# A change to a kernel

A Trainium2 kernel in raw Bass. Each change is traced through the code before it is run; then its result is given, and at the end why.

## The inputs

From the reference program:

~~~python
kernel_name = 'mk_flamingo_gated_d2_seqx_r8_d88a8e'
~~~

The reference program's inputs, by name, type and shape:

~~~text
x: float32 [4, 256, 256]
ctx_1024: float32 [4, 256, 128]
mask_BxS2_bf1: bool [4, 256]
g_xattn: float32 [2]
g_ffn: float32 [2]
L0_xattn_in_proj_w: float32 [256, 128]
L0_xattn_conv_w: float32 [256, 1, 4]
L0_xattn_conv_b: float32 [256]
L0_xattn_x_proj_w: float32 [40, 256]
L0_xattn_dt_proj_w: float32 [256, 8]
L0_xattn_dt_proj_b: float32 [256]
L0_xattn_A_log: float32 [256, 16]
L0_xattn_D: float32 [256]
L0_ffn_c_fc: float32 [256, 1024]
L0_ffn_c_proj: float32 [256, 1024]
L1_xattn_Wq: float32 [256, 2048]
L1_xattn_Wk: float32 [128, 1024]
L1_xattn_Wv: float32 [128, 1024]
L1_xattn_Wo: float32 [2048, 256]
L1_ffn_gate_w: float32 [64, 256]
L1_ffn_w_gate: float32 [64, 256, 128]
L1_ffn_w_up: float32 [64, 256, 128]
L1_ffn_w_down: float32 [64, 128, 256]
~~~

## The kernel

This version passes the check below. Parts that the changes do not touch are left out, as marked.

~~~python
from contextlib import ExitStack
import concourse.bass as bass
from concourse import mybir
F32 = mybir.dt.float32
BF16 = mybir.dt.bfloat16
U32 = mybir.dt.uint32
U8 = mybir.dt.uint8
ALU = mybir.AluOpType
ACT = mybir.ActivationFunctionType
AX = mybir.AxisListType
P = 128
NB, L, DM = 4, 256, 256
NT = NB * L // P
T = NB * L
DC = 128
ND = 2
NST, NTAP, RANK = 16, 4, 8
NPROJ = RANK + 2 * NST
HID = 1024
NH, NKV, HD = 16, 8, 128
NE, TOPK, CAP, FE = 64, 8, 128, 128
REC = DM + 2 * TOPK + 1
EPS = 1e-5
# ... lines 24 to 27 left out
WCOLS = NSLOT * SLOTW
KVCOL = WCOLS - 2 * NKV * T
def wait(eng, sem, value):
# ... lines 31 to 37 stand in the diff
            for lag, fn in stages:
                t = s - lag
                if 0 <= t < count:
                    fn(t, t % unroll, t // unroll, t)
# ... lines 42 to 48 stand in the diff
                for base in range(head, end, 1)[:unroll]:
                    for lag, fn in stages:
                        r = (base - lag) % unroll
                        fn(i * unroll + (base - lag), r, i + (base - lag - r) // unroll, base - lag)
        at = end
    straight(range(count, count + depth))
def flamingo_kernel(
    nc, x, ctx_tokens, mask, g_xattn, g_ffn, in_proj_w, conv_w, conv_b, x_proj_w, dt_proj_w, dt_proj_b,
    A_log, D_skip, c_fc, c_proj, Wq, Wk, Wv, Wo, gate_w, w_gate, w_up, w_down, out,
):
    stack = ExitStack()
    with stack:
        sem = lambda name: stack.enter_context(nc.semaphore(name))
        sbuf = lambda name, shape, dt=F32: stack.enter_context(nc.sbuf_tensor(name, shape, dt))
        NREC = NE * CAP
        xg_dram = nc.dram_tensor("dispatched", [NREC + T * TOPK, REC], F32, kind="Internal").ap()
        yk_dram = nc.dram_tensor("expert_out", [T * TOPK + NREC, DM], F32, kind="Internal").ap()
        ident = sbuf("ident", [P, P])
        identb = sbuf("identb", [P, P], BF16)
        tri = sbuf("tri", [P, P])
        ones = sbuf("ones", [P, P])
        iota_e = sbuf("iota_e", [P, NE])
# ... lines 71 to 76 stand in the diff
        xres = sbuf("xres", [P, NT, DM])
        gateT = sbuf("gateT", [P, ND, NE])
        weights = sbuf("weights", [P, WCOLS])
        kT = weights[:, KVCOL:KVCOL + NKV * T].rearrange("p (j t) -> p j t", j=NKV)
        vS = weights[:, KVCOL + NKV * T:WCOLS].rearrange("p (s c) -> p s c", s=NT)
        NTMP = 23000
        NTAIL = 2700
        tmp = sbuf("tmp", [P, NTMP])
        def carver(area, size):
            at = [0]
# ... lines 87 to 94 left out
        v2 = lambda ap, a: ap.rearrange("p (a b) -> p a b", a=a)
# ... lines 96 to 156 left out
        stf, mvf, rsf, sml, wsc = ft(16), ft(8), ft(4), ft(16), ft(16)
        tail = carver(tmp[:, NTMP - NTAIL:NTMP], NTAIL)
        xT = v2(tail(ND * T), ND)
# ... lines 160 to 192 stand in the diff
        hh = v2(ra(2 * FE), 2)
        hT = v2(ra(2 * CAP), 2)
        ysb = v2(ra(8 * DM), 8)
        wsl = v2(ra(8), 8)
        msc = v2(ra(8 * 2), 8)
        junk = v2(ra(2 * 16), 2)
        row = v2(ra(8, U32), 8)
        yall = v2(weights[:, 0:4 * TOPK * DM], 4)
        ysum = v2(ra(2 * DM), 2)
        initrec = sbuf("initrec", [P, REC])
        zeros = sbuf("zeros", [P, 1024])
        ps = stack.enter_context(nc.psum_tensor("ps", [P, 8 * 512], F32))
        bank = lambda k, n=1: ps[:, 512 * k:512 * (k + n)]
# ... lines 206 to 212 stand in the diff
        ctxT_ps, smallT_ps, ctxT_sb, smallT_sb = sem("ctxT_ps"), sem("smallT_ps"), sem("ctxT_sb"), sem("smallT_sb")
        xin_ps, upad_sb, conv_done, u_sb = sem("xin_ps"), sem("upad_sb"), sem("conv_done"), sem("u_sb")
        xdbl_ps, xdbl_sb, split_done, stacked = sem("xdbl_ps"), sem("xdbl_sb"), sem("split_done"), sem("stacked")
# ... lines 216 to 223 left out
        dve_chain, pool_chain = sem("dve_chain"), sem("pool_chain")
# ... lines 225 to 234 left out
        mask_done = sem("mask_done")
        q_ps, q_sb, vb_done = sem("q_ps"), sem("q_sb"), sem("vb_done")
        s_ps, smax_done, nm_done, exp_done, rc_done = (sem("s_ps"), sem("smax_done"), sem("nm_done"),
                                                       sem("exp_done"), sem("rc_done"))
# ... lines 239 to 249 stand in the diff
        xgT_ps, xgT_sb, gu_ps, sil_done, h_done = (sem("xgT_ps"), sem("xgT_sb"), sem("gu_ps"), sem("sil_done"),
                                                   sem("h_done"))
        hT_ps, hT_sb, yd_ps, ysb_done = sem("hT_ps"), sem("hT_sb"), sem("yd_ps"), sem("ysb_done")
        msc1, msc2, msc3, row_done = sem("msc1"), sem("msc2"), sem("msc3"), sem("row_done")
        scatter_go = sem("scatter_go")
# ... lines 255 to 261 stand in the diff
            sp.dma_start(in_n, in_proj_w.rearrange("(e p) c -> p e c", p=P)).then_inc(ld_ctx, 16)
            sp.dma_start(xres[:, :, :], x.rearrange("b (h p) d -> p (b h) d", p=P)).then_inc(ld_x, 16)
            sp.dma_start(xp_n[0:NPROJ, :], x_proj_w).then_inc(ld_small, 16)
            sp.dma_start(dtp_n, dt_proj_w.rearrange("(e p) r -> p e r", p=P)).then_inc(ld_small, 16)
            sp.dma_start(gate_n[0:NE, :], gate_w).then_inc(ld_small, 16)
# ... lines 267 to 271 left out
            sp.wait_ge(consts, NCONST)
            sp.wait_ge(pool_chain, 6)
            sp.dma_start(xg_dram[0:NREC, :].rearrange("(e c) f -> c e f", c=CAP),
                         initrec[:, :].unsqueeze(1).to_broadcast([P, NE, REC])).then_inc(init_done, 16)
            ykz = yk_dram[0:T * TOPK, :].rearrange("(p i r) d -> p i (r d)", p=P, r=4)
            sp.dma_start(ykz, zeros[:, :].unsqueeze(1).to_broadcast([P, T * TOPK // P // 4, 4 * DM])
                         ).then_inc(init_done, 16)
            sp.wait_ge(kv_sb, 32)
            sp.wait_ge(conv_done, 2)
            for w, src in enumerate((c_fc, c_proj)):
                sp.dma_start(v2(wraw[:, w], ND), src.rearrange("(c p) h -> p c h", p=P)).then_inc(ld_mlp, 16)
            def load_experts(e, slot, signal):
                dst = weights[:, bass.ds(slot * SLOTW, 2 * SLOTW)]
                gu = dst[:, 0:4 * DM].rearrange("p (w g f) -> p w g f", g=2, f=FE)
                for g, w in enumerate((w_gate, w_up)):
                    sp.dma_start(gu[:, :, g, :], w[bass.ds(e, 2)].rearrange("a (c p) f -> p (a c) f", p=P)
# ... lines 288 to 318 stand in the diff
            sp.wait_ge(init_done, 32)
            sp.wait_ge(dispatched, 16 * NT * TOPK)
            def load_xg(t, r, q, low):
# ... lines 322 to 326 left out
                src = xg_dram[bass.ds(t * CAP, 2 * CAP), :].rearrange("(a p) f -> p a f", p=P)
                sp.dma_start(xg[:, r:r + 2, :], src).then_inc(xg_ld[r // 2], 16)
# ... lines 329 to 351 left out
        def _(pool):
# ... lines 353 to 375 left out
            pool.memset(sel.bitcast(F32), 0.0).then_inc(pool_chain, 1)
            for n in range(3):
                pool.wait_ge(pool_chain, 2 + n)
                pool.affine_select(out=selv, in_=selv, compare_op=ALU.not_equal, fill=1.0,
                                   base=-(RANK + n * NPROJ), pattern=[[-1, 2 * NST], [0, P]],
                                   channel_multiplier=1).then_inc(pool_chain, 1)
            pool.wait_ge(pool_chain, 5)
            pool.wait_ge(u_sb, 2)
            for e in range(ND):
                pool.memset(dA[:, e].rearrange("p (b l) -> p b l", b=NB)[:, :, 0:1], 0.0).then_inc(sel_done, 1)
            pool.memset(ones[:, :], 1.0).then_inc(consts, 1)
            pool.memset(tri[:, :], 1.0).then_inc(consts, 1)
            pool.wait_ge(consts, 8)
            pool.affine_select(out=tri[:, :], in_=tri[:, :], compare_op=ALU.is_gt, fill=0.0, base=0,
                               pattern=[[1, P]], channel_multiplier=-1).then_inc(consts, 1)
            io = dict(allow_small_or_imprecise_dtypes=True)
# ... lines 392 to 397 stand in the diff
            pool.memset(initrec[:, DM + TOPK:REC - 1], 0.0).then_inc(consts, 1)
            pool.memset(initrec[:, REC - 1:REC], -1.0).then_inc(consts, 1)
            pool.memset(zeros[:, :], 0.0).then_inc(pool_chain, 1)
            pool.wait_ge(pool_chain, 6)
            def prods(t, r, q, low):
                for e in range(ND):
# ... lines 404 to 407 left out
                    wait(pool, prod_used, m - 1 if low > 0 or e > 0 else 0)
                    pool.tensor_tensor(prod[:, e], hst[:, e], csb[:, r], ALU.mult).then_inc(prod_done, 1)
            run_steps(pool, NST, 2, [(0, prods)])
            def rstd(src, dst, stats, tmp_count, signal, t):
                pool.wait_ge(stats, t + 1)
                pool.tensor_scalar(dst, src, EPS, None, ALU.add).then_inc(pool_chain, 1)
                tmp_count[0] += 1
                pool.wait_ge(pool_chain, tmp_count[0])
                pool.tensor_tensor(dst, dst, nhalf[:, 0:1], ALU.pow).then_inc(signal, 1)
            chain = [6]
            for s in range(NT + 6):
                if s < NT:
# ... lines 420 to 422 left out
                    rstd(mvf[:, 2 * r + 1:2 * r + 2], rsf[:, r:r + 1], st_done, chain, rstd_done, s)
                if 0 <= s - 2 < NT:
                    t, r = s - 2, (s - 2) % 2
                    pool.wait_ge(relu_done, t + 1)
                    wait(pool, qf_done, t - 1)
                    pool.tensor_tensor(sq[:, r], rl[:, r], rl[:, r], ALU.mult).then_inc(sq_done, 1)
                if 0 <= s - 5 < NT:
                    t, r = s - 5, (s - 5) % 2
# ... lines 431 to 475 stand in the diff
                pool.wait_ge(ysb_done, t + 1)
                pool.sem_inc(scatter_go, 1)
                pool.indirect_dma_start(yk_dram, bass.IndirectOffsetOnAxis(row[:, r], 0), ysb[:, r, :],
                                        None).then_inc(scattered[r % 4], 16)
            run_steps(pool, NE, 8, [(0, scatter)])
        @block.scalar
        def _(act):
# ... lines 483 to 486 left out
            act.activation(aexp, alog, ACT.Exp).then_inc(a_exp, 1)
            for n in range(2):
                act.wait_ge(ctxT_ps, n + 1)
                act.activation(ctxT[:, 512 * n:512 * n + 512], bank(n), ACT.Copy).then_inc(ctxT_sb, 1)
            act.wait_ge(consts, 5)
# ... lines 492 to 501 left out
            for t in range(NT):
                act.activation(zs[:, t], xres[:, t, :], ACT.Silu, bias=nb1[:, t:t + 1],
                               scale=rs1[:, t:t + 1]).then_inc(zs_done, 1)
# ... lines 505 to 530 left out
            def da(t, r, q, low):
                for e in range(ND):
# ... lines 533 to 537 left out
                    act.activation(bl(dA[:, e]), bl(dt[:, e]), ACT.Exp,
                                   scale=aneg[:, e, bass.ds(t, 1)]).then_inc(da_rdy, 1)
# ... lines 540 to 549 left out
            for s in range(NT + 7):
# ... lines 551 to 564 left out
                if 0 <= t < NT:
                    r = t % 2
                    act.wait_ge(r1_done, t + 1)
                    act.activation(xmid[:, r].rearrange("p c t -> p (c t)"), xr1[:, r], ACT.Copy).then_inc(mid_done, 1)
                t = s - 4
                if 0 <= t < NT:
                    r = t % 2
                    act.wait_ge(qT_ps, t + 1)
                    wait(act, o_ps, t - 1)
                    act.activation(qT[:, r].rearrange("p h t -> p (h t)"), bank(6).bitcast(BF16), ACT.Copy).then_inc(qT_sb, 1)
                t = s - 3
                if 0 <= t < NT:
# ... lines 577 to 579 left out
                    wait(act, qb_done, t - 1)
                    act.activation(qf[:, r], sq[:, r], ACT.Identity, bias=wsc[:, 8:9],
                                   scale=sml[:, 8 * r + 3:8 * r + 4]).then_inc(qf_done, 1)
                t = s - 6
# ... lines 584 to 596 stand in the diff
                    act.wait_ge(pn_done, t - 1)
# ... lines 598 to 631 stand in the diff
                    act.wait_ge(gu_ps, t - 1)
                act.activation(xgT[:, r % 2].rearrange("p c t -> p (c t)"), bank(r % 2)[:, 0:DM], ACT.Copy
# ... lines 634 to 639 left out
            def hT_evac(t, r, q, low):
# ... lines 641 to 643 left out
                act.activation(hT[:, r % 2], bank(4 + r % 2)[:, 0:CAP], ACT.Copy).then_inc(hT_sb, 1)
# ... lines 645 to 647 left out
        def _(pe):
            mm = lambda o, a, b, s, e, **k: pe.matmul(o, a, b, start=s, stop=e, **k)
# ... lines 650 to 753 left out
            for s in range(NT + 7):
# ... lines 755 to 776 left out
                if 0 <= t < NT:
                    r = t % 2
                    pe.wait_ge(qb_done, t + 1)
                    wait(pe, qT_sb, t)
# ... lines 781 to 785 left out
                    wait(pe, x2_done, t)
                    for h in range(HID // P):
                        ins = mm(bank(7)[:, 0:DM], qT[:, r, h], w2T[:, h], h == 0, h == HID // P - 1)
                    ins.then_inc(o_ps, 1)
                t = s - 6
                if 0 <= t < NT:
                    r = t % 2
                    pe.wait_ge(xn3_done, t + 1)
                    wait(pe, xT3_sb, t)
# ... lines 795 to 819 stand in the diff
                for a in range(2):
                    for c in range(2):
# ... lines 822 to 879 stand in the diff
                    pe.wait_ge(xgT_sb, t - 1)
                for c in range(ND):
                    ins = pe.transpose(bank(r % 2)[:, c * P:(c + 1) * P], xg[:, r, c * P:(c + 1) * P], ident[:, :])
# ... lines 883 to 885 left out
            def gate_up(t, r, q, low):
# ... lines 887 to 891 left out
                at = pair_at(t, r, low) + r % 2 * 2 * DM
# ... lines 893 to 912 left out
        def _(dve):
            chain = [0]
            def link(ins):
                chain[0] += 1
                ins.then_inc(dve_chain, 1)
                dve.wait_ge(dve_chain, chain[0])
# ... lines 919 to 940 left out
            for e in range(ND):
# ... lines 942 to 944 left out
                for j in range(NTAP - 1):
                    ins = dve.scalar_tensor_tensor(out=cav(e), in0=tap(e, j), scalar=cw[:, e, j:j + 1], in1=cav(e),
# ... lines 947 to 995 left out
            for b in range(NB):
                dve.wait_ge(yT_ps, b + 1)
                xv = xres[:, 2 * b:2 * b + 2, :].rearrange("p a d -> p (a d)")
# ... lines 999 to 1014 left out
            for s in range(NT + 7):
# ... lines 1016 to 1062 left out
                if 0 <= t < NT:
                    r = t % 2
                    dve.wait_ge(o_ps, t + 1)
                    dve.scalar_tensor_tensor(out=xres[:, t, :], in0=bank(7)[:, 0:DM], scalar=sml[:, 8 * r + 4:8 * r + 5],
                                             in1=xres[:, t, :], op0=ALU.mult, op1=ALU.add).then_inc(x2_done, 1)
                t = s - 5
                if 0 <= t < NT:
                    r = t % 2
                    dve.wait_ge(x2_done, t + 1)
                    link(dve.bn_stats(st3[:, 8 * r:8 * r + 6], xres[:, t, :]))
                    dve.bn_aggr(mv3[:, 2 * r:2 * r + 2], st3[:, 8 * r:8 * r + 6]).then_inc(st3_done, 1)
                    dve.wait_ge(rstd3_done, t + 1)
                    wait(dve, xT3_ps, t - 1)
                    dve.tensor_scalar(xn3[:, r], xres[:, t, :], mv3[:, 2 * r:2 * r + 1], rs3[:, r:r + 1],
                                      ALU.subtract, ALU.mult).then_inc(xn3_done, 1)
            dve.wait_ge(ld_mask, 16)
# ... lines 1079 to 1169 stand in the diff
                me = iota_e[:, bass.ds(t, 1)]
                dve.wait_ge(xg_ld[r // 2], 16 * (q + 1))
                if low >= 8:
# ... lines 1173 to 1176 left out
                dve.scalar_tensor_tensor(out=junk[:, ru, 0:8], in0=top_i, scalar=me, in1=top_w, op0=ALU.is_equal,
                                         op1=ALU.mult, accum_out=wsl[:, r]).then_inc(msc1, 1)
                dve.scalar_tensor_tensor(out=junk[:, ru, 8:16], in0=top_i, scalar=me, in1=rank1[:, :],
                                         op0=ALU.is_equal, op1=ALU.mult, accum_out=msc[:, r, 0:1]).then_inc(msc1, 1)
# ... lines 1181 to 1224 left out
~~~

## The check

Each version is built for the chip and then run in the instruction-level simulator with its race detector on. The run must end, and the outputs must be finite and agree with the reference within bounds. A version can fail by a data race, a semaphore race, a deadlock, NaN or inf, wrong values, a read of memory that it has not written, or a refusal by the build. The simulator fills memory that was never written with NaN and refuses most reads of bytes that still belong to an earlier tile.

## Change 1, to the kernel above

~~~diff
--- before.py
+++ after.py
@@ -31,7 +31,7 @@
     if isinstance(value, int) and value <= 0:
         return
     eng.wait_ge(sem, value)
-def run_steps(eng, count, unroll, stages, cuts=()):
+def run_steps(eng, count, unroll, stages, cuts=(), first=None):
     depth = max(lag for lag, _ in stages)
     def straight(steps):
         for s in steps:
@@ -42,7 +42,7 @@
     up = lambda n: -(-n // unroll) * unroll
     at = 0
     for end in (*cuts, count):
-        head = min(at + up(depth + (unroll if at == 0 else 0)), end)
+        head = min(first if first is not None else at + up(depth + (unroll if at == 0 else 0)), end)
         straight(range(at, head))
         if head < end:
             with eng.Fori(0, (end - head) // unroll) as i:
@@ -71,6 +71,7 @@
         rank1 = sbuf("rank1", [P, TOPK])
         drop_row = sbuf("drop_row", [P, NT * TOPK])
         empty_row = sbuf("empty_row", [P, NE])
+        tok8 = sbuf("tok8", [P, NT])
         nhalf = sbuf("nhalf", [P, 8])
         gates = sbuf("gates", [P, 4])
         tg = sbuf("tg", [P, 4])
@@ -160,33 +161,36 @@
         xn3 = v2(tail(2 * DM), 2)
         st3, mv3, rs3 = tail(16), tail(8), tail(4)
         ab = carver(tmp, NTMP - NTAIL)
-        vbuf = ab(NB * 2 * HD).rearrange("p (b s d) -> p b s d", b=NB, s=2)
+        vbuf = ab(2 * 2 * HD).rearrange("p (m s d) -> p m s d", m=2, s=2)
         Pn = ab(2 * 512).rearrange("p (r a s) -> p r a s", r=2, a=2)
-        qTh = v2(ab(2 * T), 2)
+        qTh = ab(2 * 2 * L).rearrange("p (m u t) -> p m u t", m=2, u=2)
         sm = ab(2 * 512).rearrange("p (r a s) -> p r a s", r=2, a=2)
         pe_ = ab(2 * 512).rearrange("p (r a s) -> p r a s", r=2, a=2)
         pT = ab(2 * 512).rearrange("p (r a s) -> p r a s", r=2, a=2)
-        attT = ab(4 * L).rearrange("p (b u t) -> p b u t", b=2, u=2)
-        wq_sb = ab(2 * ND * HD).rearrange("p (u c d) -> p u c d", u=2, c=ND)
-        wo_sb = v2(ab(2 * DM), 2)
+        attT = ab(4 * L).rearrange("p (m u t) -> p m u t", m=2, u=2)
+        wq_sb = ab(2 * ND * 2 * HD).rearrange("p (m c d) -> p m c d", m=2, c=ND)
+        wo_sb = v2(ab(NH * DM), NH)
         mx, nm, sume, rc = v2(ab(4), 2), v2(ab(4), 2), v2(ab(4), 2), v2(ab(4), 2)
         mask_sb = ab(NB * L, U8)
         maskb = v2(ab(NB * L), NB)
+        mask_now = ab(L)
         valid = ab(NB)
+        rec = v2(ab(2 * REC), 2)
+        xTr = v2(ab(DM), ND)
+        rp = v2(ab(2 * NE), 2)
+        oh = v2(ab(2 * TOPK * NE), 2)
+        ohp = ab(TOPK * NE)
+        fl = v2(ab(2 * NE), 2)
+        cum = ab(NE)
+        idxu = v2(ab(2 * TOPK, U32), 2)
+        posk = ab(TOPK)
+        locf = ab(TOPK)
+        loc2 = ab(TOPK)
+        loc = v2(ab(2 * TOPK, U32), 2)
+        rst = v2(ab(2 * 6), 2)
+        rmv = v2(ab(2 * 4), 2)
+        rsm = v2(ab(2 * 4), 2)
         ra = carver(tmp, NTMP)
-        rec = v2(ra(NT * REC), NT)
-        xTr = ra(2 * DM).rearrange("p (r c t) -> p r c t", r=2, c=ND)
-        rp = v2(ra(2 * NE), 2)
-        oh = v2(ra(2 * TOPK * NE), 2)
-        ohp = ra(TOPK * NE)
-        fl = v2(ra(2 * NE), 2)
-        cum = v2(ra(NT * NE), NT)
-        idxu = v2(ra(2 * TOPK, U32), 2)
-        posk = ra(TOPK)
-        locf = ra(TOPK)
-        loc2 = ra(TOPK)
-        loc = v2(ra(NT * TOPK, U32), NT)
-        rsm = ra(32)
         xg = v2(ra(8 * REC), 8)
         xgT = ra(2 * DM).rearrange("p (r c t) -> p r c t", r=2, c=ND)
         sil = v2(ra(2 * FE), 2)
@@ -206,7 +210,7 @@
         ld_ctx, ld_small, ld_x, ld_kv = sem("ld_ctx"), sem("ld_small"), sem("ld_x"), sem("ld_kv")
         ld_vec = sem("ld_vec")
         ld_gates, ld_mask, ld_mlp = sem("ld_gates"), sem("ld_mask"), sem("ld_mlp")
-        ld_wq, ld_wo, ld_preA, ld_preB = sem("ld_wq"), sem("ld_wo"), sem("ld_preA"), sem("ld_preB")
+        ld_wo, ld_preA, ld_preB = sem("ld_wo"), sem("ld_preA"), sem("ld_preB")
         init_done = sem("init_done")
         consts, sel_done = sem("consts"), sem("sel_done")
         tanh_done = sem("tanh_done")
@@ -239,11 +243,14 @@
         pn_done, pT_ps, pT_sb, pv_ps, att_sb, ao_ps, x3_done = (sem("pn_done"), sem("pT_ps"), sem("pT_sb"),
                                                                 sem("pv_ps"), sem("att_sb"), sem("ao_ps"), sem("x3_done"))
         rc_raw, smax_go = sem("rc_raw"), sem("smax_go")
+        ld_wq = [sem("ld_wq0"), sem("ld_wq1")]
         st4_done, rstd4_done, rec_done = sem("st4_done"), sem("rstd4_done"), sem("rec_done")
         rT_ps, rT_sb, lg_ps, rmax_done, rexp_done = (sem("rT_ps"), sem("rT_sb"), sem("lg_ps"),
                                                      sem("rmax_done"), sem("rexp_done"))
         fl_done, pos_ps, pos_used, loc_done, dispatched = (sem("fl_done"), sem("pos_ps"), sem("pos_used"),
                                                            sem("loc_done"), sem("dispatched"))
+        route_chain, route_go, rstd4_sum, cum_done, rec_free = (sem("route_chain"), sem("route_go"), sem("rstd4_sum"),
+                                                                sem("cum_done"), sem("rec_free"))
         xg_ld = [sem(f"xg_ld{r}") for r in range(4)]
         w_ld = [sem(f"w_ld{r}") for r in range(4)]
         scattered = [sem(f"scattered{r}") for r in range(4)]
@@ -255,7 +262,11 @@
         yk_ld = [sem(f"yk_ld{r}") for r in range(4)]
         ysum_done, out_done, stored = sem("ysum_done"), sem("out_done"), sem("stored")
         block = stack.enter_context(nc.Block())
-        NCONST = 17
+        NCONST = 18
+        NU = 2 * NKV
+        run_units = lambda eng, stages: run_steps(eng, NB * NU, NU, stages, first=NU)
+        def tile_at(step, h, fn):
+            return step - h, lambda t, r, q, low: fn(h, q, 2 * q + h) if r == h else None
         @block.sync
         def _(sp):
             sp.dma_start(ctxn, ctx_tokens.rearrange("b (h p) c -> p (b h) c", p=P)).then_inc(ld_ctx, 16)
@@ -288,31 +299,21 @@
                                  ).then_inc(signal, 16)
                 sp.dma_start(v2(dst[:, 4 * DM:], 2), w_down[bass.ds(e, 2)].rearrange("a p f -> p a f")
                              ).then_inc(signal, 16)
-            def load_wq(j):
-                wqv = Wq.rearrange("(c p) (h d) -> p h c d", p=P, d=HD)
-                for n in range(2):
-                    src = (wqv[:, 2 * j + n] if isinstance(j, int)
-                           else wqv[:, bass.ds(2 * j + n, 1)].rearrange("p a c d -> p (a c) d"))
-                    sp.dma_start(wq_sb[:, n], src).then_inc(ld_wq, 16)
-            def load_wo(j):
-                src = Wo[bass.ds(j * 2 * HD, 2 * HD), :].rearrange("(u d) n -> d u n", d=HD)
-                sp.dma_start(wo_sb, src).then_inc(ld_wo, 16)
+            wq_cols = Wq.rearrange("(c p) n -> p c n", p=P)
+            def load_wq(t, r, q, low):
+                if r % 2:
+                    return
+                j = r // 2
+                if low >= 4:
+                    sp.wait_ge(q_ps, NKV * q + j - 1)
+                sp.dma_start(wq_sb[:, j % 2], wq_cols[:, :, 2 * j * HD:(2 * j + 2) * HD]).then_inc(ld_wq[j % 2], 16)
             sp.wait_ge(x1_done, NB)
             for e in range(0, PRE, 2):
                 load_experts(e, e, ld_preA)
             sp.wait_ge(x2_done, NT)
-            load_wq(0)
-            load_wo(0)
             sp.dma_start(mask_sb, mask.rearrange("b s -> (b s)").partition_broadcast(P)).then_inc(ld_mask, 16)
-            def next_wq(t, r, j, low):
-                if r == 2:
-                    sp.wait_ge(q_ps, 4 * j + 4)
-                    load_wq(j + 1)
-            def next_wo(t, r, j, low):
-                if r == 7:
-                    sp.wait_ge(ao_ps, 4 * j + 4)
-                    load_wo(j + 1)
-            run_steps(sp, 8 * (NKV - 1), 8, [(0, next_wq), (2, next_wo)])
+            sp.dma_start(wo_sb, Wo.rearrange("(h d) n -> d h n", d=HD)).then_inc(ld_wo, 16)
+            run_units(sp, [(0, load_wq)])
             sp.wait_ge(x3_done, NB * NKV)
             for e in range(PRE, NSLOT, 2):
                 load_experts(e, e, ld_preB)
@@ -392,6 +393,7 @@
             pool.iota(iota_e[:, :], [[1, NE]], base=0, channel_multiplier=0, **io).then_inc(consts, 1)
             pool.iota(rank1[:, :], [[1, TOPK]], base=1, channel_multiplier=0, **io).then_inc(consts, 1)
             pool.iota(drop_row[:, :], [[P, NT * TOPK]], base=NREC, channel_multiplier=1, **io).then_inc(consts, 1)
+            pool.iota(tok8[:, :], [[P * TOPK, NT]], base=-1, channel_multiplier=TOPK, **io).then_inc(consts, 1)
             pool.iota(empty_row[:, :], [[CAP, NE]], base=T * TOPK + 1, channel_multiplier=1, **io).then_inc(consts, 1)
             pool.memset(initrec[:, 0:DM], 0.0).then_inc(consts, 1)
             pool.memset(initrec[:, DM:DM + TOPK], -1.0).then_inc(consts, 1)
@@ -431,45 +433,38 @@
                     if t >= 2:
                         pool.wait_ge(xn3_done, t - 1)
                     rstd(mv3[:, 2 * r + 1:2 * r + 2], rs3[:, r:r + 1], st3_done, chain, rstd3_done, t)
-            def vcopy(j, b):
-                src = (vS[:, 2 * b:2 * b + 2, bass.ds(j * HD, HD)])
-                pool.tensor_copy(vbuf[:, b], src).then_inc(vb_done, 1)
+            def vcopy(t, r, q, low):
+                if r % 2:
+                    return
+                j = r // 2
+                if low >= 4:
+                    pool.wait_ge(pv_ps, t - 2)
+                pool.tensor_copy(vbuf[:, j % 2], vS[:, bass.ds(2 * q, 2), j * HD:(j + 1) * HD]).then_inc(vb_done, 1)
+            def rstd4(h, q, k):
+                pool.wait_ge(st4_done, k + 1)
+                pool.sem_inc(scatter_go, 1)
+                pool.tensor_scalar(rmv[:, h, 2:3], rmv[:, h, 1:2], EPS, None, ALU.add).then_inc(rstd4_sum, 1)
+                pool.wait_ge(rstd4_sum, k + 1)
+                pool.tensor_tensor(rmv[:, h, 2:3], rmv[:, h, 2:3], nhalf[:, 0:1], ALU.pow).then_inc(rstd4_done, 1)
+            def dispatch(ranks):
+                def fn(h, q, k):
+                    pool.wait_ge(loc_done, k + 1)
+                    pool.sem_inc(scatter_go, 1)
+                    for i in ranks:
+                        pool.indirect_dma_start(xg_dram, bass.IndirectOffsetOnAxis(loc[:, h, i:i + 1], 0), rec[:, h, :],
+                                                None).then_inc(dispatched, 16)
+                    if h == 1 and ranks[-1] == TOPK - 1:
+                        pool.wait_ge(dispatched, 16 * 2 * TOPK * (q + 1))
+                        pool.sem_inc(rec_free, 1)
+                return fn
+            third = (range(0, 3), range(3, 6), range(6, TOPK))
             pool.wait_ge(kv_sb, 32)
             pool.wait_ge(x2_done, NT)
-            for b in range(NB):
-                vcopy(0, b)
-            def norm(t, r, j, low):
-                r2 = r % 2
-                pool.wait_ge(rc_done, t + 1)
-                if low >= 2:
-                    pool.wait_ge(pT_ps, t - 1)
-                pool.tensor_tensor(Pn[:, r2], pe_[:, r2], rc[:, r2].unsqueeze(2).to_broadcast([P, 2, L]),
-                                   ALU.mult).then_inc(pn_done, 1)
-            def next_v(t, r, j, low):
-                if r % 2 == 1 and low < 8 * (NKV - 1):
-                    pool.wait_ge(pv_ps, t + 1)
-                    vcopy(j + 1, r // 2)
-            run_steps(pool, 8 * NKV, 8, [(0, norm), (3, next_v)], cuts=(8 * (NKV - 1),))
-            def dispatch(t):
-                pool.wait_ge(loc_done, t + 1)
-                for k in range(TOPK):
-                    pool.indirect_dma_start(xg_dram, bass.IndirectOffsetOnAxis(loc[:, t, k:k + 1], 0), rec[:, t, :],
-                                            None).then_inc(dispatched, 16)
-            for s in range(NT):
-                r = s % 2
-                if s == 0:
-                    pool.wait_ge(x3_done, NB * NKV)
-                    pool.iota(rec[:, :, REC - 1], [[P * TOPK, NT]], base=-1, channel_multiplier=TOPK,
-                              **io).then_inc(pool_chain, 1)
-                    chain[0] += 1
-                if s >= 2:
-                    pool.wait_ge(rec_done, s - 1)
-                rstd(rsm[:, 4 * r + 1:4 * r + 2], rsm[:, 4 * r + 2:4 * r + 3], st4_done, chain, rstd4_done, s)
-                if s == 0:
-                    pool.wait_ge(init_done, 32)
-                if s >= 1:
-                    dispatch(s - 1)
-            dispatch(NT - 1)
+            pool.wait_ge(init_done, 32)
+            pool.sem_inc(rec_free, 1)
+            run_units(pool, [(1, vcopy), tile_at(20, 0, rstd4), tile_at(21, 1, rstd4),
+                             *(tile_at(26 + i, 0, dispatch(third[i])) for i in range(3)),
+                             *(tile_at(29 + i, 1, dispatch(third[i])) for i in range(3))])
             def scatter(t, r, q, low):
                 if low >= 4:
                     pool.wait_ge(scattered[r % 4], 16 * (2 * q + r // 4))
@@ -584,13 +579,15 @@
                 if 0 <= t < NT:
                     act.wait_ge(xT3_ps, t + 1)
                     act.activation(xT[:, :, t * P:(t + 1) * P], v2(bank(1)[:, 0:DM], ND), ACT.Copy).then_inc(xT3_sb, 1)
-            def q_evac(n, j, low):
-                h, uu = n // 2, n % 2
-                act.wait_ge(q_ps, 4 * j + n + 1)
-                if low > 0:
-                    act.wait_ge(s_ps, 8 * j - 8 + 4 * h + 4)
-                act.activation(qTh[:, uu, 512 * h:512 * h + 512], bank(6), ACT.Copy).then_inc(q_sb, 1)
-            def exps(t, r, j, low):
+            def q_evac(t, r, q, low):
+                if r % 2:
+                    return
+                j = r // 2
+                act.wait_ge(q_ps, NKV * q + j + 1)
+                if low >= 4:
+                    act.wait_ge(s_ps, t - 2)
+                act.activation(qTh[:, j % 2].rearrange("p u t -> p (u t)"), bank(6), ACT.Copy).then_inc(q_sb, 1)
+            def exps(t, r, q, low):
                 r2 = r % 2
                 act.wait_ge(nm_done, t + 1)
                 if low >= 2:
@@ -598,34 +595,32 @@
                 for a in range(2):
                     act.activation(pe_[:, r2, a], sm[:, r2, a], ACT.Exp, bias=nm[:, r2, a:a + 1], scale=HD ** -0.5,
                                    accum_out=sume[:, r2, a:a + 1]).then_inc(exp_done, 1)
-            def qs(t, r, j, low):
-                if r in (0, 2):
-                    q_evac(2 + r // 2, j, low - r)
-                elif r in (4, 6) and low < 8 * (NKV - 1):
-                    q_evac(r // 2 - 2, j + 1, 8)
-            def pv_evac(t, r, j, low):
-                b, uu = r // 2, r % 2
+            def norm(t, r, q, low):
+                r2 = r % 2
+                act.wait_ge(rc_done, t + 1)
+                if low >= 2:
+                    act.wait_ge(pT_ps, t - 1)
+                for a in range(2):
+                    ins = act.activation(Pn[:, r2, a], pe_[:, r2, a], ACT.Copy, scale=rc[:, r2, a:a + 1])
+                ins.then_inc(pn_done, 1)
+            def pv_evac(t, r, q, low):
+                j, uu = r // 2, r % 2
                 act.wait_ge(pv_ps, t + 1)
                 if low >= 4:
-                    act.wait_ge(ao_ps, t // 2 - 1 if isinstance(t, int) else 4 * j + b - 1)
-                act.activation(attT[:, b % 2, uu], bank(4 + r % 2)[:, 0:L], ACT.Copy).then_inc(att_sb, 1)
+                    act.wait_ge(ao_ps, NKV * q + j - 1)
+                act.activation(attT[:, j % 2, uu], bank(4)[:, uu * L:(uu + 1) * L], ACT.Copy).then_inc(att_sb, 1)
+            def rT_evac(h, q, k):
+                act.wait_ge(rT_ps, k + 1)
+                if h == 1:
+                    act.wait_ge(lg_ps, k)
+                act.activation(xTr.rearrange("p c t -> p (c t)"), bank(5)[:, 0:DM], ACT.Copy).then_inc(rT_sb, 1)
+            def rexp(h, q, k):
+                act.wait_ge(rmax_done, k + 1)
+                act.activation(rp[:, h], bank(5)[:, DM:DM + NE], ACT.Exp, bias=rsm[:, h, 0:1],
+                               accum_out=rsm[:, h, 1:2]).then_inc(rexp_done, 1)
             act.preload_act_table(ACT.Exp)
-            q_evac(0, 0, 0)
-            q_evac(1, 0, 0)
-            run_steps(act, 8 * NKV, 8, [(0, exps), (0, qs), (1, pv_evac)], cuts=(8 * (NKV - 1),))
-            for s in range(NT + 1):
-                t = s
-                if t < NT:
-                    r = t % 2
-                    act.wait_ge(rT_ps, t + 1)
-                    wait(act, lg_ps, t - 1)
-                    act.activation(xTr[:, r].rearrange("p c t -> p (c t)"), bank(r)[:, 0:DM], ACT.Copy).then_inc(rT_sb, 1)
-                t = s
-                if t < NT:
-                    r = t % 2
-                    act.wait_ge(rmax_done, t + 1)
-                    act.activation(rp[:, r], bank(2 + r)[:, 0:NE], ACT.Exp, bias=rsm[:, 8 + 4 * r:9 + 4 * r],
-                                   accum_out=rsm[:, 9 + 4 * r:10 + 4 * r]).then_inc(rexp_done, 1)
+            run_units(act, [(2, exps), (0, q_evac), (2, norm), (3, pv_evac), tile_at(22, 0, rT_evac),
+                            tile_at(23, 0, rexp), tile_at(24, 1, rT_evac), tile_at(26, 1, rexp)])
             def xgT_evac(t, r, q, low):
                 act.wait_ge(xgT_ps, t + 1)
                 if low >= 2:
@@ -795,25 +790,28 @@
                     for c in range(ND):
                         ins = pe.transpose(bank(1)[:, c * P:(c + 1) * P], xn3[:, r, c * P:(c + 1) * P], ident[:, :])
                     ins.then_inc(xT3_ps, 1)
-            def q_proj(n, j, low):
-                h, uu = n // 2, n % 2
-                pe.wait_ge(ld_wq, 32 * (j + 1))
-                if low > 0 or n > 0:
-                    pe.wait_ge(q_sb, 4 * j + n)
-                for c in range(ND):
-                    ins = mm(bank(6), wq_sb[:, uu, c], xT[:, c, 512 * h:512 * h + 512], c == 0, c == 1)
+            def q_proj(t, r, q, low):
+                if r % 2:
+                    return
+                j = r // 2
+                pe.wait_ge(ld_wq[j % 2], 16 * (NKV // 2 * q + j // 2 + 1))
+                if low >= 2:
+                    pe.wait_ge(q_sb, NKV * q + j)
+                for uu in range(2):
+                    for c in range(ND):
+                        ins = mm(bank(6)[:, uu * L:(uu + 1) * L], wq_sb[:, j % 2, c, uu * HD:(uu + 1) * HD],
+                                 xT[:, c, bass.ds(q * L, L)], c == 0, c == 1)
                 ins.then_inc(q_ps, 1)
-            def scores(t, r, j, low):
-                b, uu = r // 2, r % 2
-                pe.wait_ge(q_sb, 4 * j + 2 * (b // 2) + uu + 1)
+            def scores(t, r, q, low):
+                j, uu = r // 2, r % 2
+                pe.wait_ge(q_sb, NKV * q + j + 1)
                 if low >= 2:
                     pe.wait_ge(smax_done, 2 * t - 2)
                 for a in range(2):
-                    ins = mm(bank(r % 2)[:, a * L:(a + 1) * L], qTh[:, uu, b * L + a * P:b * L + (a + 1) * P],
-                             kT[:, j, b * L:(b + 1) * L] if isinstance(j, int)
-                             else kT[:, bass.ds(j, 1), b * L:(b + 1) * L].rearrange("p a s -> p (a s)"), True, True)
+                    ins = mm(bank(r % 2)[:, a * L:(a + 1) * L], qTh[:, j % 2, uu, a * P:(a + 1) * P],
+                             kT[:, j, bass.ds(q * L, L)], True, True)
                 ins.then_inc(s_ps, 1)
-            def p_turn(t, r, j, low):
+            def p_turn(t, r, q, low):
                 pe.wait_ge(pn_done, t + 1)
                 if low >= 2:
                     pe.wait_ge(pT_sb, t - 1)
@@ -822,58 +820,53 @@
                         ins = pe.transpose(bank(2 + r % 2)[:, c * L + a * P:c * L + (a + 1) * P],
                                            Pn[:, r % 2, a, c * P:(c + 1) * P], ident[:, :])
                 ins.then_inc(pT_ps, 1)
-            def q_groups(t, r, j, low):
-                if r in (0, 2):
-                    q_proj(2 + r // 2, j, 1)
-                elif r in (4, 6) and low < 8 * (NKV - 1):
-                    q_proj(r // 2 - 2, j + 1, 1)
-            def pv(t, r, j, low):
-                b = r // 2
+            def pv(t, r, q, low):
+                j, uu = r // 2, r % 2
                 pe.wait_ge(pT_sb, t + 1)
-                pe.wait_ge(vb_done, 4 * j + b + 1)
-                if low >= 2:
-                    pe.wait_ge(att_sb, t - 1)
+                pe.wait_ge(vb_done, NKV * q + j + 1)
+                if low >= 1:
+                    pe.wait_ge(att_sb, t)
                 for c in range(2):
-                    ins = mm(bank(4 + r % 2)[:, 0:L], vbuf[:, b, c], pT[:, r % 2, c], c == 0, c == 1)
+                    ins = mm(bank(4)[:, uu * L:(uu + 1) * L], vbuf[:, j % 2, c], pT[:, r % 2, c], c == 0, c == 1)
                 ins.then_inc(pv_ps, 1)
-            def att_out(t, r, j, low):
+            def att_out(t, r, q, low):
                 if r % 2 == 0:
                     return
-                b = r // 2
-                pe.wait_ge(ld_wo, 16 * (j + 1))
+                j = r // 2
                 pe.wait_ge(att_sb, t + 1)
-                if low > 1:
-                    pe.wait_ge(x3_done, 4 * j + b)
+                if low >= 2:
+                    pe.wait_ge(x3_done, NKV * q + j)
                 for a in range(2):
                     for uu in range(2):
-                        ins = mm(bank(7)[:, a * DM:(a + 1) * DM], attT[:, b % 2, uu, a * P:(a + 1) * P], wo_sb[:, uu],
-                                 uu == 0, uu == 1)
+                        ins = mm(bank(7)[:, a * DM:(a + 1) * DM], attT[:, j % 2, uu, a * P:(a + 1) * P],
+                                 wo_sb[:, 2 * j + uu], uu == 0, uu == 1)
                 ins.then_inc(ao_ps, 1)
+            def r_turn(h, q, k):
+                pe.wait_ge(rec_done, k + 1)
+                if h == 1:
+                    pe.wait_ge(rexp_done, k)
+                for c in range(ND):
+                    ins = pe.transpose(bank(5)[:, c * P:(c + 1) * P], rec[:, h, c * P:(c + 1) * P], ident[:, :])
+                ins.then_inc(rT_ps, 1)
+            def logits(h, q, k):
+                pe.wait_ge(rT_sb, k + 1)
+                if h == 1:
+                    pe.wait_ge(pos_used, k)
+                for c in range(ND):
+                    ins = mm(bank(5)[:, DM:DM + NE], xTr[:, c], gateT[:, c], c == 0, c == 1)
+                ins.then_inc(lg_ps, 1)
+            def positions(h, q, k):
+                pe.wait_ge(fl_done, k + 1)
+                pe.wait_ge(cum_done, k + 1)
+                if h == 0:
+                    pe.wait_ge(rT_sb, k + 2)
+                mm(bank(5)[:, DM + NE:DM + 2 * NE], tri[:, :], fl[:, h], True, False)
+                mm(bank(5)[:, DM + NE:DM + 2 * NE], ones[:, :], cum, False, True).then_inc(pos_ps, 1)
             pe.wait_ge(xT3_sb, NT)
-            q_proj(0, 0, 0)
-            q_proj(1, 0, 1)
-            run_steps(pe, 8 * NKV, 8, [(0, scores), (1, p_turn), (0, q_groups), (2, att_out), (1, pv)],
-                      cuts=(8 * (NKV - 1),))
-            for t in range(NT + 1):
-                if t < NT:
-                    r = t % 2
-                    pe.wait_ge(rec_done, t + 1)
-                    wait(pe, rT_sb, t - 1)
-                    for c in range(ND):
-                        ins = pe.transpose(bank(r)[:, c * P:(c + 1) * P], rec[:, t, c * P:(c + 1) * P], ident[:, :])
-                    ins.then_inc(rT_ps, 1)
-                    pe.wait_ge(rT_sb, t + 1)
-                    wait(pe, rexp_done, t - 1)
-                    for c in range(ND):
-                        ins = mm(bank(2 + r)[:, 0:NE], xTr[:, r, c], gateT[:, c], c == 0, c == 1)
-                    ins.then_inc(lg_ps, 1)
-                if t >= 1:
-                    k = t - 1
-                    r = k % 2
-                    pe.wait_ge(fl_done, k + 1)
-                    wait(pe, pos_used, k - 1)
-                    mm(bank(4 + r)[:, 0:NE], tri[:, :], fl[:, r], True, False)
-                    mm(bank(4 + r)[:, 0:NE], ones[:, :], cum[:, k], False, True).then_inc(pos_ps, 1)
+            pe.wait_ge(ld_wo, 16)
+            run_units(pe, [(2, scores), (3, p_turn), (0, q_proj), (4, att_out),
+                           tile_at(22, 0, r_turn), tile_at(23, 0, logits), tile_at(24, 1, r_turn),
+                           tile_at(25, 0, positions), tile_at(26, 1, logits), tile_at(28, 1, positions), (3, pv)])
             def xg_turn(t, r, q, low):
                 pe.wait_ge(xg_ld[r // 2], 16 * (q + 1))
                 if low >= 2:
@@ -1079,91 +1072,107 @@
             link(dve.tensor_scalar(maskb.rearrange("p b s -> p (b s)"), mask_sb, -1.0, 1e30, ALU.add, ALU.mult))
             link(dve.tensor_reduce(valid, maskb, AX.X, ALU.max))
             link(dve.tensor_scalar(valid, valid, -1.0, None, ALU.is_gt))
-            def smax(t, r, j, low):
-                b, r2 = r // 2, r % 2
+            dve.memset(cum, 0.0).then_inc(cum_done, 1)
+            dve.wait_ge(consts, NCONST)
+            def smax(t, r, q, low):
+                r2 = r % 2
+                if r == 0:
+                    if low >= 2:
+                        dve.wait_ge(smax_done, 2 * t)
+                    dve.tensor_copy(mask_now, maskb[:, bass.ds(q, 1)].rearrange("p a s -> p (a s)")).then_inc(mask_done, 1)
+                    dve.wait_ge(mask_done, q + 1)
                 dve.wait_ge(s_ps, t + 1)
                 if low >= 2:
                     dve.wait_ge(exp_done, 2 * t - 2)
                 dve.sem_inc(smax_go, 1)
                 for a in range(2):
-                    dve.tensor_tensor_reduce(sm[:, r2, a], bank(r2)[:, a * L:(a + 1) * L], maskb[:, b], 1.0, -3e38,
+                    dve.tensor_tensor_reduce(sm[:, r2, a], bank(r2)[:, a * L:(a + 1) * L], mask_now, 1.0, -3e38,
                                              ALU.add, ALU.max, mx[:, r2, a:a + 1]).then_inc(smax_done, 1)
                 dve.wait_ge(smax_done, 2 * t + 2)
                 dve.tensor_scalar(nm[:, r2], mx[:, r2], -(HD ** -0.5), None, ALU.mult).then_inc(nm_done, 1)
-            def pT_evac(t, r, j, low):
+            def pT_evac(t, r, q, low):
                 dve.wait_ge(pT_ps, t + 1)
                 if low >= 2:
                     dve.wait_ge(pv_ps, t - 1)
                 dve.tensor_copy(pT[:, r % 2].rearrange("p a s -> p (a s)"), bank(2 + r % 2)).then_inc(pT_sb, 1)
-            def recips(t, r, j, low):
-                b, r2 = r // 2, r % 2
+            def recips(t, r, q, low):
+                r2 = r % 2
                 dve.wait_ge(exp_done, 2 * t + 2)
                 if low >= 2:
                     dve.wait_ge(pn_done, t - 1)
                 dve.reciprocal(rc[:, r2], sume[:, r2]).then_inc(rc_raw, 1)
                 dve.wait_ge(rc_raw, t + 1)
-                dve.tensor_scalar(rc[:, r2], rc[:, r2], valid[:, b:b + 1], None, ALU.mult).then_inc(rc_done, 1)
-            def x3(t, r, j, low):
+                dve.tensor_scalar(rc[:, r2], rc[:, r2], valid[:, bass.ds(q, 1)], None, ALU.mult).then_inc(rc_done, 1)
+            def x3(t, r, q, low):
                 if r % 2 == 0:
                     return
-                b = r // 2
-                dve.wait_ge(ao_ps, 4 * j + b + 1)
-                if low >= 8:
-                    dve.wait_ge(x3_done, 4 * j + b - 3)
-                xv = xres[:, 2 * b:2 * b + 2, :].rearrange("p a d -> p (a d)")
+                j = r // 2
+                dve.wait_ge(ao_ps, NKV * q + j + 1)
+                if low >= 2:
+                    dve.wait_ge(x3_done, NKV * q + j)
+                xv = xres[:, bass.ds(2 * q, 2), :].rearrange("p a d -> p (a d)")
                 dve.scalar_tensor_tensor(out=xv, in0=bank(7), scalar=tg[:, 1:2], in1=xv, op0=ALU.mult,
                                          op1=ALU.add).then_inc(x3_done, 1)
-            run_steps(dve, 8 * NKV, 8, [(0, smax), (1, pT_evac), (0, recips), (2, x3)], cuts=(8 * (NKV - 1),))
-            dve.wait_ge(x3_done, NB * NKV)
-            link(dve.memset(cum[:, 0], 0.0))
-            dve.wait_ge(consts, NCONST)
-            for s in range(NT + 1):
-                t = s
-                if t < NT:
-                    r = t % 2
-                    v = lambda k: rsm[:, 4 * r + k:4 * r + k + 1]
-                    st = locf[:, 0:6]
-                    link(dve.bn_stats(rsm[:, 16 + 8 * r:22 + 8 * r], xres[:, t, :]))
-                    dve.bn_aggr(rsm[:, 4 * r:4 * r + 2], rsm[:, 16 + 8 * r:22 + 8 * r]).then_inc(st4_done, 1)
-                    dve.wait_ge(rstd4_done, t + 1)
-                    dve.tensor_scalar(rec[:, t, 0:DM], xres[:, t, :], v(0), v(2), ALU.subtract, ALU.mult
-                                      ).then_inc(rec_done, 1)
-                if t >= 1:
-                    k, rk = t - 1, (t - 1) % 2
-                    dve.wait_ge(pos_ps, k + 1)
-                    dve.tensor_tensor(v2(ohp, TOPK), v2(oh[:, rk], TOPK),
-                                      bank(4 + rk)[:, 0:NE].unsqueeze(1).to_broadcast([P, TOPK, NE]), ALU.mult
-                                      ).then_inc(pos_used, 1)
-                    dve.wait_ge(pos_used, k + 1)
-                    drop = drop_row[:, k * TOPK:(k + 1) * TOPK]
-                    link(dve.tensor_reduce(posk, v2(ohp, TOPK), AX.X, ALU.add))
-                    link(dve.scalar_tensor_tensor(out=locf, in0=rec[:, k, DM:DM + TOPK], scalar=float(CAP), in1=posk,
+            LINKS = 24
+            links = [0]
+            def rlink(q, ins):
+                links[0] += 1
+                ins.then_inc(route_chain, 1)
+                dve.wait_ge(route_chain, LINKS * q + links[0])
+            xk = lambda k: xres[:, bass.ds(k, 1), :].rearrange("p a d -> p (a d)")
+            def stats4(h, q, k):
+                if h == 0:
+                    links[0] = 0
+                dve.wait_ge(rec_free, q + 1)
+                dve.wait_ge(x3_done, NKV * (q + 1))
+                dve.sem_inc(route_go, 1)
+                rlink(q, dve.bn_stats(rst[:, h], xk(k)))
+                dve.sem_inc(route_go, 1)
+                dve.bn_aggr(rmv[:, h, 0:2], rst[:, h]).then_inc(st4_done, 1)
+            def norm4(h, q, k):
+                dve.wait_ge(rstd4_done, k + 1)
+                dve.tensor_copy(rec[:, h, REC - 1:REC], tok8[:, bass.ds(k, 1)])
+                dve.tensor_scalar(rec[:, h, 0:DM], xk(k), rmv[:, h, 0:1], rmv[:, h, 2:3], ALU.subtract, ALU.mult
+                                  ).then_inc(rec_done, 1)
+            def rmax(h, q, k):
+                dve.wait_ge(lg_ps, k + 1)
+                dve.tensor_reduce(rsm[:, h, 0:1], bank(5)[:, DM:DM + NE], AX.X, ALU.max, negate=True
+                                  ).then_inc(rmax_done, 1)
+            def choose(h, q, k):
+                top_i, top_w = rec[:, h, DM:DM + TOPK], rec[:, h, DM + TOPK:DM + 2 * TOPK]
+                dve.wait_ge(rexp_done, k + 1)
+                rlink(q, dve.reciprocal(rsm[:, h, 2:3], rsm[:, h, 1:2]))
+                rlink(q, dve.tensor_scalar(rp[:, h], rp[:, h], rsm[:, h, 2:3], None, ALU.mult))
+                dve.sem_inc(route_go, 1)
+                rlink(q, dve.max(top_w, rp[:, h]))
+                dve.sem_inc(route_go, 1)
+                rlink(q, dve.max_index(idxu[:, h], top_w, rp[:, h]))
+                rlink(q, dve.tensor_copy(top_i, idxu[:, h]))
+                rlink(q, dve.tensor_tensor(v2(oh[:, h], TOPK), iota_e[:, :].unsqueeze(1).to_broadcast([P, TOPK, NE]),
+                                           top_i.unsqueeze(2).to_broadcast([P, TOPK, NE]), ALU.is_equal))
+                dve.tensor_reduce(fl[:, h], oh[:, h].rearrange("p (k e) -> p e k", k=TOPK), AX.X, ALU.add
+                                  ).then_inc(fl_done, 1)
+            def slots(h, q, k):
+                drop = drop_row[:, bass.ds(k * TOPK, TOPK)]
+                dve.wait_ge(pos_ps, k + 1)
+                dve.tensor_tensor(v2(ohp, TOPK), v2(oh[:, h], TOPK),
+                                  bank(5)[:, DM + NE:DM + 2 * NE].unsqueeze(1).to_broadcast([P, TOPK, NE]), ALU.mult
+                                  ).then_inc(pos_used, 1)
+                dve.wait_ge(fl_done, k + 1)
+                dve.tensor_tensor(cum, cum, fl[:, h], ALU.add).then_inc(cum_done, 1)
+                dve.wait_ge(pos_used, k + 1)
+                rlink(q, dve.tensor_reduce(posk, v2(ohp, TOPK), AX.X, ALU.add))
+                rlink(q, dve.scalar_tensor_tensor(out=locf, in0=rec[:, h, DM:DM + TOPK], scalar=float(CAP), in1=posk,
                                                   op0=ALU.mult, op1=ALU.add))
-                    link(dve.tensor_tensor(loc2, locf, drop, ALU.subtract))
-                    link(dve.scalar_tensor_tensor(out=locf, in0=posk, scalar=float(CAP), in1=loc2, op0=ALU.is_lt,
+                rlink(q, dve.tensor_tensor(loc2, locf, drop, ALU.subtract))
+                rlink(q, dve.scalar_tensor_tensor(out=locf, in0=posk, scalar=float(CAP), in1=loc2, op0=ALU.is_lt,
                                                   op1=ALU.mult))
-                    dve.tensor_tensor(loc[:, k], locf, drop, ALU.add).then_inc(loc_done, 1)
-                if t < NT:
-                    r = t % 2
-                    w = lambda k: rsm[:, 8 + 4 * r + k:9 + 4 * r + k]
-                    dve.wait_ge(lg_ps, t + 1)
-                    dve.tensor_reduce(w(0), bank(2 + r)[:, 0:NE], AX.X, ALU.max, negate=True).then_inc(rmax_done, 1)
-                    dve.wait_ge(rexp_done, t + 1)
-                    link(dve.reciprocal(w(2), w(1)))
-                    link(dve.tensor_scalar(rp[:, r], rp[:, r], w(2), None, ALU.mult))
-                    top_w = rec[:, t, DM + TOPK:DM + 2 * TOPK]
-                    top_i = rec[:, t, DM:DM + TOPK]
-                    link(dve.max(top_w, rp[:, r]))
-                    link(dve.max_index(idxu[:, r], top_w, rp[:, r]))
-                    link(dve.tensor_copy(top_i, idxu[:, r]))
-                    ohv = v2(oh[:, r], TOPK)
-                    link(dve.tensor_tensor(ohv, iota_e[:, :].unsqueeze(1).to_broadcast([P, TOPK, NE]),
-                                           top_i.unsqueeze(2).to_broadcast([P, TOPK, NE]), ALU.is_equal))
-                    dve.tensor_reduce(fl[:, r], oh[:, r].rearrange("p (k e) -> p e k", k=TOPK), AX.X, ALU.add
-                                      ).then_inc(fl_done, 1)
-                    dve.wait_ge(fl_done, t + 1)
-                    if t + 1 < NT:
-                        link(dve.tensor_tensor(cum[:, t + 1], cum[:, t], fl[:, r], ALU.add))
+                rlink(q, dve.tensor_tensor(loc[:, h], locf, drop, ALU.add))
+                dve.sem_inc(loc_done, 1)
+            run_units(dve, [(2, smax), (3, pT_evac), (2, recips),
+                            tile_at(20, 0, stats4), tile_at(21, 0, norm4), tile_at(21, 1, stats4),
+                            tile_at(22, 1, norm4), tile_at(23, 0, rmax), tile_at(24, 0, choose), tile_at(25, 0, slots),
+                            tile_at(26, 1, rmax), tile_at(27, 1, choose), tile_at(28, 1, slots), (4, x3)])
             def rows(t, r, q, low):
                 ru = r % 2
                 top_i, top_w = xg[:, r, DM:DM + TOPK], xg[:, r, DM + TOPK:DM + 2 * TOPK]
~~~

### Trace

1. Hunks in order.
 - `run_steps` gains `first`, which sets `head`.
 - `tok8` [P,8] is a new tensor. The `ab` carving now holds a one-batch `vbuf`/`qTh`, all of `wo_sb`, `mask_now`, and the routing buffers cut to two tiles. `ra` now starts at `xg`.
 - Semaphores: `ld_wq` becomes two; `route_chain`, `route_go`, `rstd4_sum`, `cum_done` and `rec_free` are new. `NCONST` becomes 18.
 - SP loads Wq per unit pair and Wo once.
 - Pool copies V, does rstd4 and dispatches. ACT takes over `norm`.
 - PE, ACT and DVE run attention batch by batch with routing folded in. `pv` uses bank 4; routing uses bank 5.

2. Step machinery. count 64, unroll 16, `first=16`: `head` = 16, the loop has (64-16)//16 = 3 trips, and the tail runs depth more steps.
 - Could `base - lag` go negative for lag 30? At base 16 it is -14, r = 2, and `if r == h` drops it.
 - `tile_at(20,0)` has lag 20 and matches at base 20: value 0, q = i. `tile_at(31,1)` has lag 30 and matches at base 31: value 1, q = i. Trips give q = 0, 1, 2.
 - Tail: for q = 3, lag 20 gives t = 48 at s = 68, and lag 30 gives t = 49 at s = 79, below 94. Every tile is met once.

3. Space in `ab`, in words: 512+1024+1024+3072+1024+1024+4096 = 11776. The mask group brings about 13330. Routing adds 546+256+128+1024+512+128+64 and about 90, near 16080 of 20300. `ra` reaches roughly 6000, over attention buffers only; `rec` and `loc` lie above it. The first `xg` load follows `sp.wait_ge(dispatched, 16 * NT * TOPK)`, which needs every `loc_done`, hence `stats4`'s wait for 32 `x3_done`. Attention is over by then.

4. Early writes into `tmp`. SP issues mask, Wo and Wq after `x2_done` 8; Pool waits on it too; DVE waits `ld_mask`; PE waits `ld_wo`; ACT's first write follows `q_ps`. All come after the MLP phase, whose last consumer is the `x2_done` instruction. The earlier carving is left out.

5. Wq ring. Pair n = 8q+j loads `wq_sb[:, j % 2]` after `q_ps` n-1, so the projection of pair n-2 has ended. The wait is 16*(4q+j//2+1) on the parity semaphore: pairs 0, 2, 4 give 16, 32, 48, and batch 1 pair 0 gives 80, the fifth load. Can two loads feed one semaphore together? Load n+2 follows the projection of n, which waited for load n. That excludes a partial-count race of the kind the Trainium skill's DMA page describes.

6. Attention buffers. `q_evac` waits `s_ps` t-2: for pair n, t = 2n, the readers are units 2n-4 and 2n-3, count 2n-2. `vcopy` waits `pv_ps` t-2 by the same count. `pv_evac` waits `ao_ps` n-1, freeing `attT` of pair n-2.
 - `mask_now` is rewritten at r = 0 after `smax_done` 2t, all earlier readers, and read after `mask_done` q+1. No printed line increments `mask_done` elsewhere.
 - `norm` on ACT reads `pe_` after `rc_done`, which follows `exp_done`. It rewrites `Pn` after `pT_ps` t-1, meaning transpose t-2. `exps` still waits `pn_done` t-1 before reusing `pe_`.
 - A Copy with a [P,1] scale fits ACTIVATE's pointer scale.

7. PSUM. Bank 4 holds both halves: does PE write one while ACT reads the other? `pe.wait_ge(att_sb, t)` requires evacuation t-1 first. Banks 0/1 wait `smax_done` 2t-2, banks 2/3 wait `pT_sb` t-1, bank 6 waits `q_sb` n, bank 7 waits `x3_done` n. In banks 6 and 7 the two halves are closed groups one after the other, so a start flag clears no open sum.

8. Bank 5, the densest sharing, three column ranges:
 - `r_turn` 0 follows `rec_done`, behind the prior batch's last DVE read.
 - `logits` 0 follows `rT_sb`. `rmax` then ACT `rexp` read in turn.
 - `r_turn` 1 waits `rexp_done` k, so both readers have ended.
 - `positions` 0 waits `rT_sb` k+2, so ACT's second evacuation has ended.
 - `logits` 1 waits `pos_used` k, and `positions` 1 waits `fl_done`, which follows `rexp` 1.
 No two engines overlap there, as the PSUM page requires of one bank and quadrant.

9. Deadlock. ACT `pv_evac(s-3)` waits for PE `pv(s-3)`, placed after PE's tile work of step s. Does any PE tile need an ACT tile of the same step? PE 23 needs ACT 22; PE 24 needs ACT 23; PE 25 needs ACT 24 and DVE 24; PE 26 needs ACT 24 and DVE 25; PE 28 needs DVE 27. None does. DVE 23 needs PE 23, whose earlier stages need only DVE work placed before. `recips(s-2)` needs `exps(s-2)`, first on ACT. `q_evac(s)` needs `q_proj(s)`, before the PE tiles. Pool 20 and 21 serve `norm4` at DVE 21 and 22. `stats4` at 16q+20 needs `rec_free` q+1, given at Pool 16q+15. There is no cycle.

10. Link counts. Per tile: `stats4` 1, `choose` 6, `slots` 5, so 12; two tiles give `LINKS = 24`. `links` resets at h = 0, and all 24 fall in one traced body (steps 20 to 28). The numbers agree in head, loop and tail.

11. Running counts. `positions` k waits `cum_done` k+1 (the memset plus k adds). DVE adds `fl` only after `pos_ps` k+1, which also proves the previous add finished, so `cum` is neither stale nor overwritten under PE. `fl` reuse two tiles later follows the next tile's `pos_ps`, which needed that add's `cum_done`.

12. Dispatch. `loc_done` comes from a bare `sem_inc`. The PSUM page warns that a sequencer increment does not signal completion; here `rlink` first waits for the last write's `route_chain`, so the write has finished. `rec` and `loc` are reused after `rec_free`, behind `dispatched` 256(q+1), exactly all transfers issued, so no partial sum can meet it. `tok8`'s copy is older DVE work than `rec_done` and `loc_done`; its values 1024t+8p-1 match the old iota. DVE waits `NCONST` before reading it; the new iota makes 18 from 17.

13. Removed waits. Pool's `x3_done` wait goes with the iota into `rec` that it guarded; `init_done` 32 still precedes dispatch; SP's late expert loads still wait for 32 `x3_done`, after all `kT`/`vS` reads. xres slices, `valid` and `drop_row` take dynamic offsets of a kind the code already uses (`iota_e[:, bass.ds(t, 1)]`). Register use in the longer loops cannot be totalled.

14. Weighing. No printed line yields a fault. The riskiest access is bank 5 shared by three engines, closed by `pe.wait_ge(rexp_done, k)` and `pe.wait_ge(rT_sb, k + 2)`. The remaining doubt is a builder limit or left-out code; a pass is forecast.

Verdict before the run: it passes the check (chance of passing: 77 in 100).

### Result

The version passed the check.

## Why change 1 passed

A near version failed with a data race:

~~~text
PsumBankConflict: PSUM bank conflict (core 0): PE WRITE(ps) and the earlier Activation READ(ps) both use PSUM bank 5, partitions 0-31, and nothing orders them: the earlier instruction is Activation instruction #290 and engine PE is only synchronized with Activation instructions through #289.
Prior Instruction I-1804 : ACT Activation wait:S[lg_ps]>=R[Activation_tmp_1763] out=[dt.float32@tmp_set+13878:[[23000, 128], [1, 256]]] in=[dt.float32@ps_set+2560:[[4096, 128], [1, 256]], 0, 1, 0] func=ActivationFunctionType.Copy  update:S[rT_sb]++1
[cut]
~~~

From that version to this one:

~~~diff
--- before.py
+++ after.py
@@ -859,4 +859,6 @@
                 pe.wait_ge(fl_done, k + 1)
                 pe.wait_ge(cum_done, k + 1)
+                if h == 0:
+                    pe.wait_ge(rT_sb, k + 2)
                 mm(bank(5)[:, DM + NE:DM + 2 * NE], tri[:, :], fl[:, h], True, False)
                 mm(bank(5)[:, DM + NE:DM + 2 * NE], ones[:, :], cum, False, True).then_inc(pos_ps, 1)
~~~

The easiest place to break was PSUM bank 5, where `positions` for tile h = 0 (PE step 25) follows `r_turn` for h = 1 (step 24). ACT's `rT_evac` for h = 1 may still be reading the bank. The other waits do not cover that read: `fl_done` comes from `choose` of tile k and `cum_done` from DVE. `pe.wait_ge(rT_sb, k + 2)` covers it, because tile k+1's evacuation makes the count k+2.

The near version lacks only that wait. Its message names an ACT Copy from `ps_set+2560`, which is 5 × 512, 256 columns wide, to +13878, where `xTr` lies. The Copy waits on `lg_ps`, as `rT_evac` does only for h = 1. The PE instruction is cut off; the changed lines make it likely the `positions` matmul. PE was synchronized through #289, likely the step-24 `pv_evac` that `att_out` awaits at step 25, just before #290.

The columns differ (0–255 against 320–383), but the rule is per bank and quadrant. The message and the Trainium skill's PSUM page agree that two engines may not use one bank and quadrant together, whatever the columns. PE's other routing writes to bank 5 are held back by `rec_done`, the `rT_sb` wait in `logits`, `rexp_done`, `pos_used` and `fl_done`. The chip itself: not run.

The trace in hindsight. The forecast was right. Step 8 decided it: it names `rT_sb` k+2 as the line that lets ACT's second evacuation end before `positions` 0, which is what the near version lacked.

Step 9 has a false phrase: "need only DVE work placed before". PE's earlier stages also wait on ACT: `p_turn` on `pn_done`, `att_out` on `att_sb`. Both come from ACT's step before, so no cycle follows.

The sums recount: 13332 words before `rec`, and 13332 + 546 = 13878 matches the message's address for `xTr`.

Step 4 rested on the left-out earlier carving and step 13 left register use uncounted; the pass settles both for the build and simulator.

To carry over. When several small PSUM results are packed into one bank, list every engine's reads of that bank between two PE writes, and check that each write waits for all of them, including the evacuation of the next tile when two tiles are interleaved.
